# A change to a kernel

A Trainium2 kernel in raw Bass. Each change is traced through the code before it is run; then its result is given, and at the end why.

## The inputs

The reference program's inputs, by name, type and shape:

~~~text
L0_attn_x: float32 [4, 1024, 256]
L0_attn_Wqkvg: float32 [1024, 256]
L0_attn_bqkvg: float32 [1024]
L0_attn_wave_frequency: float32 [16]
L0_attn_wave_damping: float32 [16]
L0_attn_wave_phase: float32 [16]
L0_attn_field_coupling: float32 [16, 16]
L0_attn_Wout: float32 [256, 256]
L0_attn_bout: float32 [256]
L0_ffn_w_gate: float32 [704, 256]
L0_ffn_w_up: float32 [704, 256]
L0_ffn_w_down: float32 [256, 704]
L1_attn_w_qkv: float32 [256, 768]
L1_attn_w_out: float32 [256, 256]
L1_attn_b_out: float32 [256]
L1_ffn_Wr: float32 [256, 8]
L1_ffn_Wg: float32 [8, 256, 512]
L1_ffn_Wu: float32 [8, 256, 512]
L1_ffn_Wd: float32 [8, 512, 256]
L1_ffn_Sg: float32 [256, 512]
L1_ffn_Su: float32 [256, 512]
L1_ffn_Sd: float32 [512, 256]
~~~

## The kernel

This version passes the check below. Parts that the changes do not touch are left out, as marked.

~~~python
import concourse.bass as bass
from concourse import mybir
from contextlib import ExitStack
F32 = mybir.dt.float32
F32R = mybir.dt.float32r
BF16, F16 = mybir.dt.bfloat16, mybir.dt.float16
U32, U16 = mybir.dt.uint32, mybir.dt.uint16
ALU = mybir.AluOpType
ACT = mybir.ActivationFunctionType
AX = mybir.AxisListType
P = 128
B, N, D = 4, 1024, 256
T = B * N
NT = T // P
TB = N // P
KD = D // P
NCH = T // 512
CH = 512
HEADS, G = 16, 512
HD = D // HEADS
LAST = G - 2
# ... lines 22 to 25 left out
C_ID, C_IOTA, C_CAUSAL, C_CHAN = 0, 128, 640, 896
C_HALF = 912
C_EPS = 920
C_TRI, C_ONE, C_DOWN = 928, 1056, 1184
C_TOKEN = 1192
C_END = 1224
FF = 704
FFP = 768
# ... lines 34 to 41 left out
GROUPS = ((DIRECT, 8),) + tuple((i, min(i + 4, NE)) for i in range(8, NE, 4))
STAGES = 6
PARTS = 2 * (2 * KD * EH + EH // P * D) // (2 * D)
SLOTS = 3
AHEAD = 2
RX = 6
ORDER = ((0, 1, 6, 7, 4, 5, 2, 3), (4, 5, 2, 3, 0, 1, 6, 7))
COLUMN = (0, 1, 6, 7, 2, 3, 4, 5)
FEATURE = ((1, 5, 3), (3, 5, 1))
NP = NT // 2
EARLY_AT = 76 * 1024
TOP = 133 * 1024
BLK = 16
BELOW_ONE = 1 - 2.0 ** -24
MAGIC = 1.0625 * 2.0 ** 22
XB, HB = 2 * D // BLK, 2 * FF // BLK
# ... lines 58 to 63 stand in the diff
    return c // 2 * 3 + h if isinstance(c, int) else (c - h) + (c - h) // 2 + h
def build(nc, cst, xT, x, wqkvgT, wave_cols, bias_cols, coupling_rows, woutT, bout, wgu_rows, wd_rows, wqk_T, wo_rows, bo, wr, experts, out):
    ctx = ExitStack()
    with ctx:
# ... lines 68 to 72 left out
            t = nc.alloc_sbuf_tensor_at(name, shape, dt, offset=base + place["at"])
# ... lines 74 to 76 left out
        def sem(name):
            return ctx.enter_context(nc.semaphore(name))
        arena = ctx.enter_context(nc.sbuf_tensor("arena", [P, 206 * 1024 // 4], F32))
        base = nc.sbuf_base - 206 * 1024
        PS = ctx.enter_context(nc.psum_tensor("PS", [P, 8, 512], F32))
        X = sb("X", [P, NT, D])
        C = sb("C", [P, C_END])
        ident = C[:, C_ID:C_ID + P]
        st6 = sb("st6", [P, 8, 6])
        mv = sb("mv", [P, 8, 2])
# ... lines 87 to 95 left out
        xraw = sb("xraw", [P, 2, KD, CH])
        xh, xl = sb("xh", [P, 2, KD, CH], F32R), sb("xl", [P, 2, KD, CH], F32R)
        eq, rq, eg, ek, rk = (sb(n, [P, 2, CH]) for n in ("eq", "rq", "eg", "ek", "rk"))
        qf, kf = sb("qf", [P, 2, CH]), sb("kf", [P, 2, CH])
        features_end = place["at"]
        MC = sb("MC", [P, KD, D])
        we = [sb("we_0", [P, 2 * FFP])]
        QG = sb("QG", [P, KD, 2, N])
        DEP = sb("DEP", [P, KD, CH])
        dsum = sb("dsum", [P, KD, 2])
        cosA, sinA, cosB, sinB = (sb(n, [P, KD, CH]) for n in ("cosA", "sinA", "cosB", "sinB"))
        F1, F2, S1, S2 = (sb(n, [P, KD, CH]) for n in ("F1", "F2", "S1", "S2"))
        Y = sb("Y", [P, KD, CH])
        y_end = place["at"]
        wm, wes = sb("wm", [P, 2 * FFP], BF16), sb("wes", [P, 2, 2 * FFP // BLK])
        place["at"] = y_end + 4 * KD * CH
        gcol = sb("gcol", [P, KD])
        wave_at = place["at"] + 4 * KD * N
        Wv = sb("Wv", [P, 2, KD, N])
# ... lines 115 to 118 left out
        wc = sb("wc", [P, 3, KD])
        bc = sb("bc", [P, 8])
        nbc = sb("nbc", [P, 2])
        ob, obr = sb("ob", [2, D]), sb("obr", [2, 2, D], F32R)
        onr = sb("onr", [2, P], F32R)
        nmr = sb("nmr", [P, 8])
        sm = sb("sm", [P, 24, KD])
# ... lines 126 to 197 left out
        inner = [nc.alloc_sbuf_tensor_at(f"inner{c}", [P, 4, CH], F32, offset=base + place["at"] - 8 * 1024 * (3 - c)) for c in range(AHEAD)]
# ... lines 199 to 251 left out
        d_raw2 = sem("d_raw_on")
        xt_kept, d_lx, p_dev, high_part = (sem("d_" + n) for n in ("xt_kept", "lx", "p_dev", "high_part"))
        (ld_c, ld_wq, ld_wc, ld_x, ld_wo, ld_cp, ld_x0, ld_x1, s_out) = (
            sem(n) for n in ("ld_c", "ld_wq", "ld_wc", "ld_x", "ld_wo", "ld_cp", "ld_x0", "ld_x1", "s_out"))
        ld_xc = (ld_x0, ld_x1)
        (wq_hi, wq_lo, x_hi, x_lo, proj, act_q, dve_a, dve_v, act_s, dve_s, turns_done, pe_s) = (
            sem(n) for n in ("wq_hi", "wq_lo", "x_hi", "x_lo", "proj", "act_q", "dve_a", "dve_v",
                             "act_s", "dve_s", "turns_done", "pe_s"))
# ... lines 260 to 266 stand in the diff
            hi, lo = ((WGh[:, g], WGl[:, g]) if g < 4 else
                      (WD[:, 3 * (g - 4):3 * (g - 3)].rearrange("p a c -> p (a c)"), None))
# ... lines 269 to 276 left out
        def _(sp):
            sp.dma_start(wraw[:], wqkvgT).then_inc(ld_wq, 16)
            for h in range(2):
# ... lines 280 to 289 stand in the diff
                    sp.dma_start(xraw[:, h], xT[:, :, bass.ds((2 * b + h) * CH, CH)]).then_inc(ld_xc[h], 16)
            sp.wait_ge(proj, 8 * 2 * B)
            sp.dma_start(wrow[:], wd_rows).then_inc(ld_b2, 16)
            sp.wait_ge(ln_done, B)
            sp.dma_start(cw[:, 0:2], wqk_T).then_inc(c_ld, 16)
            sp.dma_start(cw[:, 2], wo_rows).then_inc(c_ld, 16)
            sp.dma_start(ob2[:], bo.partition_broadcast(P)).then_inc(c_ld, 16)
            sp.wait_ge(b_ln, NP)
            sp.dma_start(shared_raw[:], experts[E]).then_inc(d_raw, 16)
# ... lines 299 to 332 left out
        def _(act):
# ... lines 334 to 346 left out
            act.wait_ge(dve_s, 1)
            for m in range(KD):
                act.activation(cpe[:, m], cpl[:, m], ACT.Exp, bias=cs[:, 0, m:m + 1], accum_out=cs[:, 1, m:m + 1]).then_inc(act_s, 1)
            act.wait_ge(ld_wc, 32)
            act.activation(sm[:, 0], wc[:, 1], ACT.Abs)
            act.drain()
            act.activation(sm[:, 1], sm[:, 0], ACT.Exp, scale=-1.0)
# ... lines 354 to 407 stand in the diff
                    if i % 3 == 0:
                        act.drain()
                    act.activation(deviant[:, i % 3], X[:, b * TB + i], ACT.Copy, scale=1.0 / D, accum_out=mv[:, i, 0:1])
                act.drain()
                act.activation(rstd[:], mv[:, :, 0], ACT.Copy, scale=-(D ** -0.5))
                act.drain()
            def variances(b):
                for i in range(TB):
                    if i % 3 == 0:
                        act.drain()
                    last_ = act.activation(deviant[:, i % 3], X[:, b * TB + i], ACT.Square, scale=D ** -0.5, bias=rstd[:, i:i + 1], accum_out=mv[:, i, 1:2])
                last_.then_inc(mv_done, 1)
            def attention_normalise(b):
                act.wait_ge(rs_done, b + 1)
                for i in range(TB):
                    last_ = act.activation(X[:, b * TB + i], X[:, b * TB + i], ACT.Identity, scale=rstd[:, i:i + 1], bias=nmr[:, i:i + 1])
                last_.then_inc(ln_done, 1)
# ... lines 425 to 444 left out
            def weights_high(g):
                act.wait_ge(wt, g + 1)
                act.activation(weights[g][0], weights[g][2], ACT.Copy).then_inc(wt_hi, 1)
            def x_size(u, par):
                act.wait_ge(xq_n, u + 1)
                act.activation(bm[:, par], bx[:, par], ACT.Abs, scale=MAGIC).then_inc(xq_m, 1)
            def h_size(v, par):
# ... lines 452 to 460 stand in the diff
            act.preload_act_table(ACT.Silu)
            weights_high(3)
            def x_high(u, par):
                act.wait_ge(xt, u + 1)
                wait(act, gu, 2 * (u - 1))
                act.activation(bxh[:, par].rearrange("p t k c -> p (t k c)"), PS[:, 4], ACT.Copy).then_inc(xt_hi, 1)
# ... lines 467 to 475 left out
            def normalise(v, par):
                act.wait_ge(b_rs, v + 1)
                for i in range(2):
                    last_ = act.activation(X[:, 2 * v + i], X[:, 2 * v + i], ACT.Identity, scale=brs[:, par, i:i + 1], bias=bnm[:, par, i:i + 1])
                last_.then_inc(b_ln, 1)
            def step(u, par):
# ... lines 482 to 491 left out
                if live(u, 1, NP + 1):
# ... lines 493 to 498 stand in the diff
            attention_normalise(1)
# ... lines 500 to 512 stand in the diff
            step(NP - 2, 0)
            step(NP - 1, 1)
            act.wait_ge(c_ld, 48)
            act.activation(cwh[:].rearrange("p a k c -> p (a k c)"), cw[:].rearrange("p a k c -> p (a k c)"), ACT.Copy).then_inc(c_whi, 1)
            def fold_high():
                for j in range(2):
                    act.wait_ge(c_wp, j + 1)
                    act.activation(QKh[:, j].rearrange("p k c -> p (k c)"), PS[:, 2 + j], ACT.Copy, scale=(SCALE, 1.0)[j]).then_inc(c_whi, 1)
# ... lines 521 to 544 left out
            def normalise_chunk(c, h):
                act.wait_ge(c_rs, c + 1)
                for i in range(4):
                    last_ = act.activation(X[:, 4 * c + i], X[:, 4 * c + i], ACT.Identity, scale=crs[:, h, i:i + 1], bias=cnm[:, h, i:i + 1])
# ... lines 549 to 693 left out
        def _(pool):
# ... lines 695 to 704 left out
            def inverse_deviation(b):
                pool.wait_ge(mv_done, b + 1)
                wait(pool, ln_done, b)
                pool.tensor_tensor(rstd[:], mv[:, :, 1], C[:, C_EPS:C_EPS + TB], ALU.add)
                pool.tensor_tensor(nmr[:], zrow[:, 0:TB], mv[:, :, 0], ALU.subtract)
                pool.drain()
                pool.tensor_tensor(rstd[:], rstd[:], C[:, C_HALF:C_HALF + TB], ALU.pow)
                pool.drain()
                pool.tensor_tensor(nmr[:], nmr[:], rstd[:], ALU.mult).then_inc(rs_done, 1)
            with pool.Fori(1, B - 1) as b:
                inverse_deviation(b - 1)
            def dequantise(dst, x_, s_, n, done):
                pool.tensor_tensor(dst.rearrange("p (b e) -> p b e", e=BLK), x_.rearrange("p (b e) -> p b e", e=BLK),
                                   s_.unsqueeze(2).to_broadcast([P, n // BLK, BLK]), ALU.mult).then_inc(done, 1)
            def x_grid(u, par):
                pool.wait_ge(xq_a, u + 1)
# ... lines 721 to 727 stand in the diff
                wait(pool, ht, 2 * v - 2)
                for i in range(2):
                    half = slice(i * FF, (i + 1) * FF)
# ... lines 731 to 741 left out
            def step(u, par):
                if live(u, -1, NP - 2):
                    x_grid(u + 2, par)
                if live(u, 3, NP + 3):
                    deviation(u - 3, 1 - par)
# ... lines 747 to 759 stand in the diff
            for u in range(NP - 2, NP + 1):
                step(u, u % 2)
            pool.wait_ge(c_ld, 48)
            def add_bias(c, h):
                pool.wait_ge(c_xt, c + 1)
                rows = X[:, bass.ds(4 * c, 4)]
                pool.tensor_tensor(rows, rows, ob2[:, :].unsqueeze(1).to_broadcast([P, 4, D]), ALU.add).then_inc(c_bias, 1)
# ... lines 767 to 800 left out
            def split_part(e, n):
                place_, half, cols = (e + 2) % SLOTS, n % 2, slice(n // 2 * 2 * D, (n // 2 + 1) * 2 * D)
# ... lines 803 to 805 left out
                else:
                    pool.wait_ge(high_part, PARTS // 2 * (e - 2) + n // 2 + 1)
                    last_ = pool.tensor_tensor(lo, raw, hi.bitcast(F32), ALU.subtract)
# ... lines 809 to 813 left out
            def keep(g):
                first, end = GROUPS[g]
# ... lines 816 to 870 left out
            def deviation4(n, first, end, strips=slice(0, 4), done=d_rs):
                chunks, width = slice(first, end), strips.stop - strips.start
                eps, half = (C[:, at:at + width].unsqueeze(1).to_broadcast([P, end - first, width]) for at in (C_EPS, C_HALF))
# ... lines 874 to 896 left out
        def _(dve):
# ... lines 898 to 925 left out
            dve.tensor_scalar(S1[:], F1[:], ROUND, ROUND, ALU.add, ALU.subtract)
            dve.drain()
# ... lines 928 to 954 stand in the diff
                    dve.scalar_tensor_tensor(qf[:, m], eq[:, m], 1.0, rq[:, m], ALU.min, ALU.add).then_inc(dve_a, 1)
            def keys(c):
# ... lines 957 to 1019 stand in the diff
                dve.drain()
                dve.reciprocal(sm[:, 12], sm[:, 12])
# ... lines 1022 to 1060 stand in the diff
                dve.tensor_tensor(dsum[:, :, 0:1], dsum[:, :, 0:1], DEP[:, :, G - 1:G], ALU.add)
                for S in (S1, S2):
                    dve.tensor_tensor(S[:, :, spare], S[:, :, before], sm[:, 18].unsqueeze(2), ALU.mult)
# ... lines 1064 to 1072 left out
                dve.tensor_tensor(F1[:, :, last], S1[:, :, last], cosB[:, :, last], ALU.mult)
                dve.tensor_tensor(F2[:, :, last], S2[:, :, last], sinB[:, :, last], ALU.mult)
                dve.drain()
# ... lines 1076 to 1090 stand in the diff
                dve.wait_ge(ld_x, 16)
                for i in range(first, end):
# ... lines 1093 to 1107 stand in the diff
                dve.tensor_reduce(s_, blocks(src), AX.X, ALU.max, apply_absolute_value=True)
            def scales(s_, inv):
# ... lines 1110 to 1117 left out
            def to_grid(x_, m_, done):
                dve.scalar_tensor_tensor(x_, m_, MAGIC, x_, ALU.max, ALU.add)
                dve.drain()
                dve.scalar_tensor_tensor(x_, m_, MAGIC, x_, ALU.max, ALU.subtract).then_inc(done, 1)
# ... lines 1122 to 1134 left out
            def h_scaled(v, par):
                over_scale(hx[:, par], hv[:].rearrange("p i c -> p (i c)"), qinv[:, XB:], q_scaled)
# ... lines 1137 to 1181 stand in the diff
            dve.wait_ge(ln_done, 1)
# ... lines 1183 to 1190 stand in the diff
            weights_low(3)
            def x_low(u, par):
                dve.wait_ge(xt_hi, u + 1)
                dve.tensor_tensor(bxl[:, par].rearrange("p t k c -> p (t k c)"), PS[:, 4],
                                  bxh[:, par].rearrange("p t k c -> p (t k c)").bitcast(F32), ALU.subtract).then_inc(xt_lo, 1)
            def residual(v):
                wait(dve, b_rs, v - 1)
                dve.wait_ge(down, 2 * v + 2)
                rows = X[:, bass.ds(2 * v, 2)]
                dve.tensor_tensor(rows, PS[:, 7].rearrange("p (t d) -> p t d", d=D), rows, ALU.add).then_inc(b_sum, 1)
            def statistics(v, par):
# ... lines 1202 to 1205 left out
                for i in range(2):
                    last_ = dve.bn_aggr(bmv[:, par, i], st6[:, i])
                last_.then_inc(b_mv, 1)
# ... lines 1209 to 1212 left out
            def step(u, par, weights=False):
                has_x, has_h = live(u, -1, NP - 2), live(u, 1, NP + 1)
# ... lines 1215 to 1220 stand in the diff
                    part = slice(0 if has_x else XB, XB + HB if has_h else XB)
                    scales(qsc[:, par, part], qinv[:, part])
                if has_x:
                    x_scaled(u + 2, par)
                if has_h:
                    h_scaled(u - 1, 1 - par)
# ... lines 1227 to 1233 stand in the diff
                    to_grid(wq1[:], wq2[:], q_grid)
                if live(u, 3, NP + 3):
                    residual(u - 3)
# ... lines 1237 to 1245 left out
            dve.wait_ge(ld_b2, 16)
            largest(wsc[:], wrow[:])
# ... lines 1248 to 1260 stand in the diff
            step(NP - 1, 1)
            dve.wait_ge(c_whi, 1)
            dve.tensor_tensor(cwl[:].rearrange("p a k c -> p (a k c)"), cw[:].rearrange("p a k c -> p (a k c)"),
                              cwh[:].rearrange("p a k c -> p (a k c)").bitcast(F32), ALU.subtract).then_inc(c_wlo, 1)
            def fold_low():
                for j in range(2):
                    dve.wait_ge(c_whi, j + 2)
                    dve.scalar_tensor_tensor(QKl[:, j].rearrange("p k c -> p (k c)"), PS[:, 2 + j], (SCALE, 1.0)[j],
                                             QKh[:, j].rearrange("p k c -> p (k c)").bitcast(F32), ALU.mult, ALU.subtract).then_inc(c_wlo, 1)
            step_pair = step
            def x_low(c, h):
                dve.wait_ge(c_xhi, halves(c, h) + 1)
                dve.tensor_tensor(XTl[:, h, :, P:], PS[:, 0:2], XTh[:, h, :, P:].bitcast(F32), ALU.subtract).then_inc(c_xlo, 1)
                if h == 1:
                    dve.tensor_copy(XTl[:, 1, :, 0:P], XTl[:, 0, :, CH:].bitcast(F32)).then_inc(c_xlo, 1)
# ... lines 1276 to 1307 left out
            def statistics_chunk(c, h):
# ... lines 1309 to 1311 left out
                for i in range(4):
                    last_ = dve.bn_aggr(cmv[:, h, i], st6[:, i])
# ... lines 1314 to 1347 left out
            def x_low(n, h, rows):
                dve.wait_ge(d_xhi, n + 1)
                dve.tensor_tensor(DTl[:, h], rows, DTh[:, h].bitcast(F32), ALU.subtract).then_inc(d_xlo, 1)
# ... lines 1351 to 1493 left out
            def gated(c, part):
                if part == 0:
                    dve.wait_ge(d_gr[c], 16 * (8 if c < NCH - 1 else 4))
                dve.drain()
                for t in range(2 * (part % 2), 2 * (part % 2) + 2):
                    at = 4 * c + t
                    dve.scalar_tensor_tensor(X[:, at], gathered[c][:, part // 2, t], gate[:, part // 2, at:at + 1], X[:, at], ALU.mult, ALU.add)
# ... lines 1501 to 1586 left out
            dve.tensor_scalar(X[:, at], X[:, at], rstd4[:, last, 3:4], nmr4[:, last, 3:4], ALU.mult, ALU.add).then_inc(d_last, 1)
        @block.tensor
        def _(pe):
            def three(out_, wh, wl, vh, vl, first, last_):
# ... lines 1591 to 1600 stand in the diff
                        wait(pe, (act_q, act_g, act_k)[j // 2], KD * (c - 1) + j % 2 + 1)
# ... lines 1602 to 1623 stand in the diff
                    mm.then_inc(proj, 1)
            def couple(b, c, first=0, end=CH):
                pe.wait_ge(mix_scaled, KD)
                for m in range(KD):
                    pe.wait_ge(act_q, KD * c + m + 1)
                    for k in range(KD):
                        mm = pe.matmul(PS[:, m, first:end], MC[:, k, m * P:(m + 1) * P], Y[:, k, first:end], start=k == 0, stop=k == KD - 1)
                    mm.then_inc(coup, 1)
# ... lines 1632 to 1648 left out
            for k in range(KD):
                pe.wait_ge(act_q, k + 1)
                for m in range(KD):
                    t = pe.transpose(PS[:, k, m * P:(m + 1) * P], QG[:, m, 1, CH + k * P:CH + (k + 1) * P], ident)
                t.then_inc(pe_s, 1)
# ... lines 1654 to 1662 stand in the diff
                    out_project(b - 1)
            def weights_transpose(g):
# ... lines 1665 to 1668 left out
                for j in range(6):
                    if g < 4:
                        src = we[g // 2][:, j * D + (g % 2) * P:j * D + (g % 2 + 1) * P]
                    else:
                        i = 3 * (g - 4) + j // 2
# ... lines 1674 to 1680 stand in the diff
            out_project(B - 2, 0, TB // 2)
# ... lines 1682 to 1689 stand in the diff
            out_bias(2 * B - 1)
            out_project(B - 1, 0, TB // 2 - 1)
            pe.wait_ge(w_tail, KD * B)
            out_project(B - 1, TB // 2 - 1, TB // 2)
# ... lines 1694 to 1700 stand in the diff
                wait(pe, xt_lo, u)
# ... lines 1702 to 1729 left out
            def step(u, par):
                if live(u, 0, NP):
                    gate_up(u, par, 0)
                if live(u, -1, NP - 1):
                    x_transpose(u + 1)
                if live(u, 3, NP + 3):
                    down_(u - 3, 1)
                if live(u, 2, NP + 2):
                    h_transpose(u - 2, par, 0)
                if live(u, 0, NP):
                    gate_up(u, par, 1)
                if live(u, 2, NP + 2):
                    down_(u - 2, 0)
                    h_transpose(u - 2, par, 1)
# ... lines 1744 to 1775 left out
            def queries(c, h):
                pe.wait_ge(c_xlo, halves(c, h) + 1)
                wait(pe, c_res, 4 * (c - 1))
                if c == 0:
                    pe.wait_ge(c_wlo, 3)
                for m in range(KD):
                    for k in range(KD):
                        mm = three(PS[:, 2 + m], QKh[:, 0, k, m * P:(m + 1) * P], QKl[:, 0, k, m * P:(m + 1) * P],
                                   XTh[:, h, k, P:], XTl[:, h, k, P:], k == 0, k == KD - 1)
                mm.then_inc(c_y, 1)
            def values(c, h):
                if not isinstance(c, int) or c + 1 < NCH:
                    pe.wait_ge(c_xlo, halves(c + 1, 1 - h) + 1)
                for w in range(4):
                    for k in range(KD):
                        at = slice(P + w * P, 2 * P + w * P)
                        mm = three(PS[:, w // 2, (w % 2) * D:(w % 2 + 1) * D], XTh[:, h, k, at], XTl[:, h, k, at],
                                   QKh[:, 1, k], QKl[:, 1, k], k == 0, k == KD - 1)
                mm.then_inc(c_z, 1)
# ... lines 1795 to 1825 left out
            def step(c, h):
                if live(c, 0, NCH):
                    if c == 0:
                        pe.wait_ge(c_bias, 1)
                    scores(c, h)
                if live(c, -2, NCH - 2):
                    x_transpose(c + 2, h)
                if live(c, -1, NCH - 1):
                    queries(c + 1, 1 - h)
                if live(c, 0, NCH):
                    p_transpose(c)
                if live(c, -1, NCH - 1):
                    values(c + 1, 1 - h)
                if live(c, 0, NCH):
                    outputs(c, h)
# ... lines 1841 to 2045 left out
        xT=by_channel(x.T),
# ... lines 2047 to 2076 left out
~~~

## The check

Each version is built for the chip and then run in the instruction-level simulator with its race detector on. The run must end, and the outputs must be finite and agree with the reference within bounds. A version can fail by a data race, a semaphore race, a deadlock, NaN or inf, wrong values, a read of memory that it has not written, or a refusal by the build. The simulator fills memory that was never written with NaN and refuses most reads of bytes that still belong to an earlier tile. The race detector takes semaphore waits and drains, with what follows from them, as order. Queue order serves between TensorE's matmuls and transposes, except in the row-tile case below; on another engine it does not order a compute instruction's write after an earlier compute instruction's read, whatever the distance. It also counts as data races, when nothing orders them, two engines on one PSUM bank and 32-partition quadrant, reads included; two matmuls from different row tiles of one tiling mode into one bank and quadrant; and two Pool instructions in which different Q7 cores both read or both write the same 16 partitions, the cores being counted from each operand's start partition. A wait on an engine's compute instruction covers its earlier compute instructions. Most reads of SBUF or PSUM bytes last written under another tensor's name are refused, padding included.

## Change 1, to the kernel above

~~~diff
--- before.py
+++ after.py
@@ -58,6 +58,10 @@
 def wait(eng, sem, n):
     if not isinstance(n, int) or n > 0:
         eng.wait_ge(sem, n)
+def order(c):
+    return (0, 1, 4, 5, 2, 3, 6, 7) if c == 2 else ORDER[c % 2]
+def coupled(b):
+    return 2 * (b + (b > 0))
 def live(u, first, end):
     return not isinstance(u, int) or first <= u < end
 def halves(c, h):
@@ -260,7 +264,6 @@
         (mix_set, kernel_set, mix_scaled, y_sum, coup, wave0, w_tail, oproj, ob_rows, ln_sum, ln_done) = (
             sem(n) for n in ("mix_set", "kernel_set", "mix_scaled", "y_sum", "coup", "wave0", "w_tail",
                              "oproj", "ob_rows", "ln_sum", "ln_done"))
-        dve_r = sem("dve_r")
         mv_done, rs_done, act_g, act_k = sem("mv_done"), sem("rs_done"), sem("act_g"), sem("act_k")
         weights = []
         for g in range(6):
@@ -280,10 +283,16 @@
                 sp.dma_start(xraw[:, h], xT[:, :, h * CH:(h + 1) * CH]).then_inc(ld_xc[h], 16)
             sp.dma_start(woraw[:], woutT).then_inc(ld_wo, 16)
             sp.dma_start(ob[:], bout.partition_broadcast(2)).then_inc(ld_wo, 16)
+            sp.wait_ge(x_hi, 1)
+            sp.wait_ge(x_lo, 1)
+            sp.dma_start(xraw[:, 0], xT[:, :, 2 * CH:3 * CH]).then_inc(ld_xc[0], 16)
             sp.dma_start(X[:], x).then_inc(ld_x, 16)
+            sp.wait_ge(x_hi, 2)
+            sp.wait_ge(x_lo, 2)
+            sp.dma_start(xraw[:, 1], xT[:, :, 3 * CH:4 * CH]).then_inc(ld_xc[1], 16)
             sp.dma_start(we[0][:], wgu_rows[:, 0]).then_inc(ld_b, 16)
             sp.dma_start(we[1][:], wgu_rows[:, 1]).then_inc(ld_b, 16)
-            with sp.Fori(1, B) as b:
+            with sp.Fori(2, B) as b:
                 for h in range(2):
                     sp.wait_ge(x_hi, 2 * b + h - 1)
                     sp.wait_ge(x_lo, 2 * b + h - 1)
@@ -354,54 +363,56 @@
             act.activation(sm[:, 2], wc[:, 1], ACT.Exp)
             act.drain()
             act.activation(sm[:, 3], sm[:, 1], ACT.Ln, bias=1.0).then_inc(act_s, 1)
-            def features(b, h, rectify=True):
-                c = 2 * b + h
-                for j in ORDER[h]:
-                    if j >= 6:
-                        continue
-                    m = j % 2
-                    act.wait_ge(proj, 8 * c + ORDER[h].index(j) + 1)
-                    wait(act, dve_a, 6 * (c - 1) + FEATURE[1 - h][j // 2] + m)
-                    ps = PS[:, j]
-                    if j < 2:
-                        exp_ = act.activation(eq[:, m], ps, ACT.Exp, bias=bc[:, j:j + 1])
-                        if rectify:
-                            act.activation(rq[:, m], ps, ACT.Relu, bias=bc[:, j:j + 1]).then_inc(act_q, 1)
-                        else:
-                            exp_.then_inc(act_q, 1)
-                    elif j < 4:
-                        act.activation(eg[:, m], ps, ACT.Tanh, bias=nbc[:, m:m + 1], scale=0.5).then_inc(act_g, 1)
-                    else:
-                        exp_ = act.activation(ek[:, m], ps, ACT.Exp, bias=bc[:, j - 2:j - 1])
-                        if rectify:
-                            act.activation(rk[:, m], ps, ACT.Relu, bias=bc[:, j - 2:j - 1]).then_inc(act_k, 1)
-                        else:
-                            exp_.then_inc(act_k, 1)
-                if not isinstance(b, int) or b < B - 1:
+            def feature(c, j):
+                m = j % 2
+                act.wait_ge(proj, 8 * c + order(c).index(j) + 1)
+                wait(act, dve_a, 6 * (c - 1) + FEATURE[1 - c % 2][j // 2] + m)
+                ps = PS[:, j]
+                if j < 2:
+                    act.activation(eq[:, m], ps, ACT.Exp, bias=bc[:, j:j + 1])
+                    act.activation(rq[:, m], ps, ACT.Relu, bias=bc[:, j:j + 1]).then_inc(act_q, 1)
+                elif j < 4:
+                    act.activation(eg[:, m], ps, ACT.Tanh, bias=nbc[:, m:m + 1], scale=0.5).then_inc(act_g, 1)
+                else:
+                    act.activation(ek[:, m], ps, ACT.Exp, bias=bc[:, j - 2:j - 1])
+                    act.activation(rk[:, m], ps, ACT.Relu, bias=bc[:, j - 2:j - 1]).then_inc(act_k, 1)
+            def next_high(b, h):
+                if b < B - 1:
                     act.wait_ge(ld_xc[h], 16 * (b + 2))
-                    act.wait_ge(proj, 8 * (c + 1))
+                    act.wait_ge(proj, 8 * (2 * b + h + 1))
                     act.activation(xh[:, h], xraw[:, h], ACT.Copy).then_inc(x_hi, 1)
+            def features(b, h):
+                for j in order(2 * b + h):
+                    if j < 6:
+                        feature(2 * b + h, j)
+                next_high(b, h)
             features(0, 0)
             for k in range(KD):
                 act.wait_ge(pe_s, k + 1)
                 act.activation(MC[:, k], PS[:, k, 0:D], ACT.Copy).then_inc(act_s, 1)
-            act.wait_ge(dve_s, 3)
-            for m in range(KD):
-                act.activation(Wv[:, 0, m, 0:CH], C[:, C_IOTA:C_IOTA + CH], ACT.Exp, scale=sm[:, 8, m:m + 1]).then_inc(act_s, 1)
             for i, (cos_, sin_, turns) in enumerate(TABLES):
                 act.wait_ge(turns_done, i + 1)
                 for m in range(KD):
                     act.activation(sin_[:, m], turns[:, m], ACT.Sin, bias=sm[:, 15, m:m + 1], scale=-TWO_PI).then_inc(act_s, 1)
                 for m in range(KD):
                     act.activation(cos_[:, m], cos_[:, m], ACT.Sin, bias=sm[:, 14, m:m + 1], scale=-TWO_PI).then_inc(act_s, 1)
-            features(0, 1, rectify=False)
+            for j in (0, 1, 4, 5):
+                feature(1, j)
+            act.wait_ge(dve_s, 3)
+            for m in range(KD):
+                act.activation(Wv[:, 0, m, 0:CH], C[:, C_IOTA:C_IOTA + CH], ACT.Exp, scale=sm[:, 8, m:m + 1]).then_inc(act_s, 1)
+            for j in (2, 3):
+                feature(1, j)
             act.wait_ge(kernel_set, KD)
             for m in range(KD):
                 act.activation(Wv[:, 0, m, CH:], Wv[:, 0, m, 0:CH], ACT.Abs, accum_out=sm[:, 12, m:m + 1]).then_inc(act_s, 1)
+            next_high(0, 1)
             def wave(b, par):
+                ahead = b == 0 or b == B - 1
+                first = LAST if ahead else LAST + 1
                 for m in range(KD):
-                    act.wait_ge(wave0, KD * b + m + 1)
-                    act.activation(Wv[:, par, m, LAST + 1:], QG[:, m, par, LAST + 1:], ACT.Copy, scale=gcol[:, m:m + 1]).then_inc(w_tail, 1)
+                    act.wait_ge(wave0, coupled(b) + KD * ahead + m + 1)
+                    act.activation(Wv[:, par, m, first:], QG[:, m, par, first:], ACT.Copy, scale=gcol[:, m:m + 1]).then_inc(w_tail, 1)
             def means(b):
                 act.wait_ge(ln_sum, TB // 2 * (b + 1))
                 for i in range(TB):
@@ -452,9 +463,7 @@
                 act.wait_ge(q_scaled, v + 4)
                 act.activation(hm[:, par], hx[:, par], ACT.Abs, scale=MAGIC).then_inc(q_sized, 1)
             weights_high(0)
-            for m in range(KD):
-                act.wait_ge(wave0, KD * B + m + 1)
-                act.activation(Wv[:, (B - 1) % 2, m, LAST:], QG[:, m, (B - 1) % 2, LAST:], ACT.Copy, scale=gcol[:, m:m + 1]).then_inc(w_tail, 1)
+            wave(B - 1, 1)
             weights_high(1)
             x_size(0, 0)
             weights_high(2)
@@ -493,6 +502,8 @@
                     h_size(u - 1, 1 - par)
                 if live(u, 2, NP + 2):
                     h_high(2 * u - 4, 0)
+                if isinstance(u, int) and (u == 0 or u == 2):
+                    means(2 + u // 2)
                 if live(u, 0, NP):
                     gate_up(2 * u + 1, 1)
             step(-1, 1)
@@ -500,13 +511,15 @@
             act.wait_ge(q_scaled, 3)
             act.activation(wq2[:], wq1[:], ACT.Abs, scale=MAGIC).then_inc(q_sized, 1)
             step(0, 0)
-            attention_normalise(2)
+            variances(2)
             step(1, 1)
             weights_high(4)
             weights_high(5)
+            attention_normalise(2)
+            step(2, 0)
+            variances(3)
+            step(3, 1)
             attention_normalise(3)
-            step(2, 0)
-            step(3, 1)
             with act.Fori(2, NP // 2 - 1) as r:
                 step(2 * r, 0)
                 step(2 * r + 1, 1)
@@ -721,7 +734,7 @@
                 wait(pool, xt, u)
                 dequantise(bq[:], bx[:, par], qsc[:, par, 0:XB], 2 * D, xq_b)
             x_grid(0, 0)
-            pool.wait_ge(y_sum, B + 1)
+            pool.wait_ge(y_sum, B + 2)
             pool.memset(hq[:, :, :, FF:], 0.0)
             def h_grid(v, par):
                 pool.wait_ge(q_grid, v + 4)
@@ -747,13 +760,14 @@
                 if live(u, 1, NP + 1):
                     h_grid(u - 1, 1 - par)
             step(-1, 1)
-            inverse_deviation(B - 2)
             step(0, 0)
             pool.wait_ge(q_grid, 3)
             dequantise(wrow[:], wq1[:], wsc[:], 2 * FFP, wq_b)
+            inverse_deviation(B - 2)
+            step(1, 1)
+            step(2, 0)
             inverse_deviation(B - 1)
-            for u in range(1, 4):
-                step(u, u % 2)
+            step(3, 1)
             with pool.Fori(2, NP // 2 - 1) as r:
                 step(2 * r, 0)
                 step(2 * r + 1, 1)
@@ -928,27 +942,37 @@
             dve.tensor_tensor(F1[:], F1[:], S1[:], ALU.subtract)
             dve.wait_ge(act_s, 2)
             dve.reciprocal(cs[:, 2], cs[:, 1]).then_inc(dve_s, 1)
+            dve.wait_ge(act_s, 3)
+            dve.tensor_scalar(sm[:, 9], sm[:, 1], 1.0, -1.0, ALU.add, ALU.add)
+            dve.tensor_scalar(sm[:, 18], sm[:, 2], 1.0, None, ALU.add)
+            dve.tensor_tensor(sm[:, 19], sm[:, 3], sm[:, 1], ALU.mult)
+            dve.tensor_scalar(sm[:, 22], wc[:, 1], 0.0, None, ALU.max)
             dve.drain()
             for m in range(KD):
                 dve.scalar_tensor_tensor(Wv[:, 0, m, 0:CH], iota, sm[:, 5, m:m + 1], F1[:, m], ALU.mult, ALU.add)
+            dve.tensor_scalar(sm[:, 10], sm[:, 9], 0.0, None, ALU.is_equal)
+            dve.reciprocal(sm[:, 18], sm[:, 18])
             dve.drain()
             dve.tensor_scalar(F2[:], Wv[:, 0, :, 0:CH], ROUND, None, ALU.add)
             for m in range(KD):
                 dve.tensor_scalar(S1[:, m], Wv[:, 0, m, 0:CH], sm[:, 17, m:m + 1], None, ALU.add)
+            dve.tensor_tensor(sm[:, 9], sm[:, 9], sm[:, 10], ALU.add)
+            dve.tensor_tensor(sm[:, 10], sm[:, 10], sm[:, 1], ALU.mult)
             dve.drain()
             dve.scalar_tensor_tensor(F2[:], F2[:], ROUND, Wv[:, 0, :, 0:CH], ALU.subtract, ALU.subtract)
             dve.tensor_scalar(S2[:], S1[:], ROUND, None, ALU.add)
+            dve.reciprocal(sm[:, 9], sm[:, 9])
+            dve.tensor_tensor(sm[:, 22], sm[:, 22], sm[:, 10], ALU.add)
             dve.drain()
             dve.scalar_tensor_tensor(S2[:], S2[:], ROUND, S1[:], ALU.subtract, ALU.subtract)
+            dve.tensor_tensor(sm[:, 19], sm[:, 19], sm[:, 9], ALU.mult)
             split_low(0, 1)
             dve.drain()
             for cos_, _, turns in TABLES:
                 dve.tensor_scalar(cos_[:].bitcast(U32), turns[:].bitcast(U32), 0x7FFFFFFF, None, ALU.bitwise_and).then_inc(turns_done, 1)
-            def rectified(j, r_, done, at):
-                for m in range(KD):
-                    dve.wait_ge(done, KD + m + 1)
-                    dve.tensor_scalar(r_[:, m], PS[:, j + m], bc[:, at + m:at + m + 1], 0.0, ALU.add, ALU.max).then_inc(dve_r, 1)
-                dve.drain()
+            dve.tensor_tensor(sm[:, 8], sm[:, 22], sm[:, 19], ALU.add)
+            dve.drain()
+            dve.tensor_scalar(sm[:, 8], sm[:, 8], -1.0, None, ALU.mult).then_inc(dve_s, 1)
             def queries(c):
                 for m in range(KD):
                     dve.wait_ge(act_q, KD * c + m + 1)
@@ -957,63 +981,34 @@
                 for m in range(KD):
                     dve.wait_ge(act_k, KD * c + m + 1)
                     dve.scalar_tensor_tensor(kf[:, m], ek[:, m], 1.0, rk[:, m], ALU.min, ALU.add).then_inc(dve_a, 1)
+            def gated(c, par):
+                tok = slice(c % 2 * CH, (c % 2 + 1) * CH)
+                dve.drain()
+                for m in range(KD):
+                    dve.wait_ge(act_g, KD * c + m + 1)
+                    dve.scalar_tensor_tensor(QG[:, m, par, tok], eg[:, m], 1.0, qf[:, m], ALU.add, ALU.mult).then_inc(dve_a, 1)
+            def values(c):
+                for m in range(KD):
+                    dve.wait_ge(proj, 8 * c + order(c).index(6 + m) + 1)
+                    if c % 2 == 0:
+                        dve.scalar_tensor_tensor(DEP[:, m], PS[:, 6 + m], bc[:, 4 + m:5 + m], kf[:, m],
+                                                 ALU.add, ALU.mult).then_inc(dve_v, 1)
+                    else:
+                        dve.scalar_tensor_tensor(kf[:, m], PS[:, 6 + m], bc[:, 4 + m:5 + m], kf[:, m],
+                                                 ALU.add, ALU.mult, accum_out=dsum[:, m, 0:1]).then_inc(dve_v, 1)
             def half(b, par, h):
                 c = 2 * b + h
-                tok = slice(h * CH, (h + 1) * CH)
                 if h == 0:
                     queries(c)
                     keys(c)
                 else:
                     keys(c)
                     queries(c)
-                dve.drain()
-                for m in range(KD):
-                    dve.wait_ge(act_g, KD * c + m + 1)
-                    dve.scalar_tensor_tensor(QG[:, m, par, tok], eg[:, m], 1.0, qf[:, m], ALU.add, ALU.mult).then_inc(dve_a, 1)
-                for m in range(KD):
-                    dve.wait_ge(proj, 8 * c + ORDER[h].index(6 + m) + 1)
-                    if h == 0:
-                        dve.scalar_tensor_tensor(DEP[:, m], PS[:, 6 + m], bc[:, 4 + m:5 + m], kf[:, m],
-                                                 ALU.add, ALU.mult).then_inc(dve_v, 1)
-                    else:
-                        dve.scalar_tensor_tensor(kf[:, m], PS[:, 6 + m], bc[:, 4 + m:5 + m], kf[:, m],
-                                                 ALU.add, ALU.mult, accum_out=dsum[:, m, 0:1]).then_inc(dve_v, 1)
-                dve.drain()
-            dve.wait_ge(act_s, 3)
-            dve.tensor_scalar(sm[:, 9], sm[:, 1], 1.0, -1.0, ALU.add, ALU.add)
-            dve.tensor_scalar(sm[:, 18], sm[:, 2], 1.0, None, ALU.add)
-            dve.tensor_tensor(sm[:, 19], sm[:, 3], sm[:, 1], ALU.mult)
-            dve.tensor_scalar(sm[:, 22], wc[:, 1], 0.0, None, ALU.max)
-            dve.drain()
-            dve.tensor_scalar(sm[:, 10], sm[:, 9], 0.0, None, ALU.is_equal)
-            dve.reciprocal(sm[:, 18], sm[:, 18])
-            dve.drain()
-            dve.tensor_tensor(sm[:, 9], sm[:, 9], sm[:, 10], ALU.add)
-            dve.tensor_tensor(sm[:, 10], sm[:, 10], sm[:, 1], ALU.mult)
-            dve.drain()
-            dve.reciprocal(sm[:, 9], sm[:, 9])
-            dve.tensor_tensor(sm[:, 22], sm[:, 22], sm[:, 10], ALU.add)
-            dve.drain()
-            dve.tensor_tensor(sm[:, 19], sm[:, 19], sm[:, 9], ALU.mult)
-            dve.drain()
-            dve.tensor_tensor(sm[:, 8], sm[:, 22], sm[:, 19], ALU.add)
-            dve.drain()
-            dve.tensor_scalar(sm[:, 8], sm[:, 8], -1.0, None, ALU.mult).then_inc(dve_s, 1)
+                gated(c, par)
+                values(c)
+                dve.drain()
             half(0, 0, 0)
             split_low(1, 0)
-            dve.wait_ge(ld_wo, 32)
-            dve.tensor_copy(onr[:], C[0:2, C_ONE:C_ONE + P])
-            dve.tensor_copy(obr[:, 1], ob[:])
-            dve.drain()
-            dve.tensor_tensor(obr[:, 0], ob[:], obr[:, 1].bitcast(F32), ALU.subtract)
-            dve.drain()
-            dve.tensor_copy(obr[0:1, 0], ob[0:1, :]).then_inc(ob_rows, 1)
-            rectified(4, rk, act_k, 2)
-            for m in range(KD):
-                dve.wait_ge(act_s, 14 + m)
-                dve.tensor_tensor(Wv[:, 0, m, 0:CH], Wv[:, 0, m, 0:CH], cosB[:, m], ALU.mult).then_inc(kernel_set, 1)
-            rectified(0, rq, act_q, 0)
-            half(0, 0, 1)
             def mix_scale():
                 dve.wait_ge(act_s, 17)
                 dve.tensor_scalar(sm[:, 12], sm[:, 12], 1e-8, None, ALU.max)
@@ -1022,39 +1017,28 @@
                 dve.drain()
                 for k in range(KD):
                     dve.tensor_scalar(MC[:, k], MC[:, k], sm[:, 12, k:k + 1], 0.5, ALU.mult, ALU.mult).then_inc(mix_scaled, 1)
-            def conv(b):
-                dve.drain()
-                dve.tensor_tensor(dsum[:, :, 0:1], dsum[:, :, 0:1], DEP[:, :, G - 1:G], ALU.add)
-                dve.drain()
-                dve.tensor_tensor(DEP[:, :, LAST:LAST + 1], DEP[:, :, LAST:LAST + 1], dsum[:, :, 0:1], ALU.add)
-                dve.drain()
+            def recurrences():
                 dve.tensor_tensor(F1[:], DEP[:], cosA[:], ALU.mult)
                 dve.tensor_tensor(F2[:], DEP[:], sinA[:], ALU.mult)
                 dve.drain()
                 for S, F in ((S1, F1), (S2, F2)):
                     for m in range(KD):
                         dve.tensor_tensor_scan(S[:, m], sm[:, 18, m:m + 1].to_broadcast([P, CH]), F[:, m], 0.0, ALU.mult, ALU.add)
-                if b == 0:
-                    mix_scale()
-                else:
-                    residual(b - 1)
+            def rotate():
                 dve.drain()
                 dve.tensor_tensor(F1[:], S1[:], cosB[:], ALU.mult)
                 dve.tensor_tensor(F2[:], S2[:], sinB[:], ALU.mult)
                 dve.drain()
                 dve.tensor_tensor(Y[:], F1[:], F2[:], ALU.add).then_inc(y_sum, 1)
-            def conv_ahead(b):
-                dve.tensor_tensor(F1[:], DEP[:], cosA[:], ALU.mult)
-                dve.tensor_tensor(F2[:], DEP[:], sinA[:], ALU.mult)
-                dve.drain()
-                for S, F in ((S1, F1), (S2, F2)):
-                    for m in range(KD):
-                        dve.tensor_tensor_scan(S[:, m], sm[:, 18, m:m + 1].to_broadcast([P, CH]), F[:, m], 0.0, ALU.mult, ALU.add)
-                dve.drain()
-                dve.tensor_tensor(F1[:], S1[:], cosB[:], ALU.mult)
-                dve.tensor_tensor(F2[:], S2[:], sinB[:], ALU.mult)
-                dve.drain()
-                dve.tensor_tensor(Y[:], F1[:], F2[:], ALU.add).then_inc(y_sum, 1)
+            def conv(b):
+                dve.drain()
+                dve.tensor_tensor(dsum[:, :, 0:1], dsum[:, :, 0:1], DEP[:, :, G - 1:G], ALU.add)
+                dve.drain()
+                dve.tensor_tensor(DEP[:, :, LAST:LAST + 1], DEP[:, :, LAST:LAST + 1], dsum[:, :, 0:1], ALU.add)
+                dve.drain()
+                recurrences()
+                residual(b - 1)
+                rotate()
             def conv_last_column():
                 last, before, spare = (slice(i, i + 1) for i in (LAST, LAST - 1, LAST + 1))
                 dve.drain()
@@ -1076,15 +1060,15 @@
                 dve.tensor_tensor(Y[:, :, last], F1[:, :, last], F2[:, :, last], ALU.add).then_inc(y_sum, 1)
             def wave_ahead(b, par):
                 for m in range(KD):
-                    dve.wait_ge(coup, KD * b + m + 1)
+                    dve.wait_ge(coup, coupled(b) + m + 1)
                     dve.tensor_tensor(Wv[:, par, m, 0:LAST], PS[:, m, 0:LAST], QG[:, m, par, 0:LAST], ALU.mult).then_inc(wave0, 1)
             def wave_last_column(b):
                 for m in range(KD):
-                    dve.wait_ge(coup, KD * (b + 1) + m + 1)
+                    dve.wait_ge(coup, coupled(b) + KD + m + 1)
                     dve.tensor_copy(gcol[:, m:m + 1], PS[:, m, LAST:LAST + 1]).then_inc(wave0, 1)
             def wave(b, par):
                 for m in range(KD):
-                    dve.wait_ge(coup, KD * b + m + 1)
+                    dve.wait_ge(coup, coupled(b) + m + 1)
                     dve.tensor_copy(gcol[:, m:m + 1], PS[:, m, LAST:LAST + 1])
                     dve.tensor_tensor(Wv[:, par, m, 0:LAST + 1], PS[:, m, 0:LAST + 1], QG[:, m, par, 0:LAST + 1], ALU.mult).then_inc(wave0, 1)
             def residual(b, first=0, end=TB // 2):
@@ -1093,15 +1077,6 @@
                     dve.wait_ge(oproj, TB * b + 2 * i + 2)
                     rows = X[:, bass.ds(b * TB + 2 * i, 2)]
                     dve.tensor_tensor(rows, PS[:, 2 + i].rearrange("p (t d) -> p t d", d=D), rows, ALU.add).then_inc(ln_sum, 1)
-            def attention_statistics(b):
-                dve.drain()
-                for i in range(TB):
-                    dve.bn_stats(st6[:, i], X[:, b * TB + i])
-                wait(dve, rs_done, b)
-                dve.drain()
-                for i in range(TB):
-                    last_ = dve.bn_aggr(mv[:, i], st6[:, i])
-                last_.then_inc(mv_done, 1)
             def blocks(v):
                 return v.rearrange("p (b e) -> p b e", e=BLK)
             def largest(s_, src):
@@ -1137,45 +1112,69 @@
             def h_to_grid(v, par):
                 dve.wait_ge(q_sized, v + 4)
                 to_grid(hx[:, par], hm[:, par], q_grid)
-            def early_scaled(g):
+            def early_largest(g):
                 dve.wait_ge(ld_b, 16 * (g + 1))
                 largest(wes[:, g], we[g][:])
+            def early_scaled(g):
                 scales(wes[:, g], wei[:])
                 over_scale(we[g][:], we[g][:], wei[:], q_scaled)
-            def early_to_grid(g):
-                dve.wait_ge(q_sized, g + 1)
-                to_grid(we[g][:], wm[:], q_grid)
+            def early_dequantised(g):
                 dve.drain()
                 dve.tensor_tensor(blocks(we[g][:]), blocks(we[g][:]), wes[:, g].unsqueeze(2).to_broadcast([P, 2 * FFP // BLK, BLK]),
                                   ALU.mult).then_inc(wq_b, 1)
             def weights_low(g):
                 dve.wait_ge(wt_hi, g + 1)
                 dve.tensor_tensor(weights[g][1], weights[g][2], weights[g][0].bitcast(F32), ALU.subtract).then_inc(wt_lo, 1)
-            conv(0)
+            recurrences()
+            keys(1)
+            dve.drain()
+            values(1)
+            for m in range(KD):
+                dve.wait_ge(act_s, 14 + m)
+                dve.tensor_tensor(Wv[:, 0, m, 0:CH], Wv[:, 0, m, 0:CH], cosB[:, m], ALU.mult).then_inc(kernel_set, 1)
+            rotate()
+            queries(1)
+            gated(1, 0)
+            mix_scale()
+            conv_last_column()
             split_low(1, 1)
+            dve.wait_ge(ld_wo, 32)
+            dve.tensor_copy(onr[:], C[0:2, C_ONE:C_ONE + P])
+            dve.tensor_copy(obr[:, 1], ob[:])
+            dve.drain()
+            dve.tensor_tensor(obr[:, 0], ob[:], obr[:, 1].bitcast(F32), ALU.subtract)
+            dve.drain()
+            dve.tensor_copy(obr[0:1, 0], ob[0:1, :]).then_inc(ob_rows, 1)
             half(1, 1, 0)
+            wave_ahead(0, 0)
             split_low(2, 0)
-            wave(0, 0)
+            early_largest(0)
+            wave_last_column(0)
             early_scaled(0)
             half(1, 1, 1)
             conv(1)
             split_low(2, 1)
-            early_to_grid(0)
+            dve.wait_ge(q_sized, 1)
+            to_grid(we[0][:], wm[:], q_grid)
+            early_dequantised(0)
             half(2, 0, 0)
             split_low(3, 0)
             wave(1, 1)
+            early_largest(1)
             early_scaled(1)
             half(2, 0, 1)
             conv(2)
             split_low(3, 1)
-            early_to_grid(1)
             half(3, 1, 0)
             wave(2, 0)
-            conv_ahead(3)
+            recurrences()
+            rotate()
             half(3, 1, 1)
             conv_last_column()
             wave_ahead(3, 1)
             residual(2, 0, 2)
+            dve.wait_ge(q_sized, 2)
+            to_grid(we[1][:], wm[:], q_grid)
             weights_low(0)
             residual(2, 2, 4)
             wave_last_column(3)
@@ -1183,8 +1182,8 @@
             x_largest(0, 0)
             scales(qsc[:, 0, 0:XB], qinv[:, 0:XB])
             x_scaled(0, 0)
+            early_dequantised(1)
             weights_low(1)
-            attention_statistics(2)
             x_to_grid(0, 0)
             weights_low(2)
             residual(3)
@@ -1215,6 +1214,8 @@
                 if has_h:
                     dve.drain()
                     h_largest(u - 1, 1 - par)
+                if isinstance(u, int) and u == -1:
+                    x_low(0, 0)
                 if has_x:
                     x_largest(u + 2, par)
                 if has_x or has_h:
@@ -1227,7 +1228,7 @@
                 if live(u, 0, NP):
                     dve.drain()
                     hidden(2 * u, 0)
-                if live(u, -1, NP - 1):
+                if live(u, 0, NP - 1):
                     x_low(u + 1, 1 - par)
                 if weights:
                     dve.wait_ge(q_sized, 3)
@@ -1248,13 +1249,14 @@
             scales(wsc[:], winv[:])
             over_scale(wq1[:], wrow[:], winv[:], q_scaled)
             step(0, 0, weights=True)
-            attention_statistics(B - 1)
             step(1, 1)
-            dve.wait_ge(ln_done, B - 1)
+            dve.wait_ge(ln_done, 2)
             step(2, 0)
             step(3, 1)
+            step(4, 0)
+            step(5, 1)
             dve.wait_ge(ln_done, B)
-            with dve.Fori(2, NP // 2 - 1) as r:
+            with dve.Fori(3, NP // 2 - 1) as r:
                 step(2 * r, 0)
                 step(2 * r + 1, 1)
             step(NP - 2, 0)
@@ -1591,10 +1593,10 @@
                 pe.matmul(out_, wh, vh, start=first, stop=False)
                 pe.matmul(out_, wh, vl, start=False, stop=False)
                 return pe.matmul(out_, wl, vh, start=False, stop=last_)
-            def project(b, h):
+            def project(b, h, blocks=slice(0, 8)):
                 c = 2 * b + h
                 pe.wait_ge(x_hi, c + 1)
-                for j in ORDER[h]:
+                for j in order(c)[blocks]:
                     o = COLUMN[j]
                     cols = slice(o * P, (o + 1) * P)
                     if j < 6:
@@ -1602,22 +1604,19 @@
                     else:
                         wait(pe, dve_v, KD * (c - 1) + j - 5)
                     if h == 1 and j < 2:
-                        wait(pe, wave0, KD * (b - 1) + j + 1)
                         if b == 0:
                             pe.wait_ge(act_s, 4 + j)
-                    if c == 2 and j < 2:
-                        pe.wait_ge(dve_r, KD + j + 1)
-                    if c == 2 and 4 <= j < 6:
-                        pe.wait_ge(dve_r, j - 3)
+                        else:
+                            pe.wait_ge(wave0, coupled(b) - KD + j + 1)
                     if h == 0 and 2 <= j < 6:
                         wait(pe, ln_sum, TB // 2 * (b - 1))
                     for k in range(KD):
                         pe.matmul(PS[:, j], WQh[:, k, cols], xh[:, h, k], start=k == 0, stop=False)
                     for k in range(KD):
-                        if j == ORDER[0][0] and c == 0:
+                        if j == order(0)[0] and c == 0:
                             pe.wait_ge(wq_lo, k + 1)
                         pe.matmul(PS[:, j], WQl[:, k, cols], xh[:, h, k], start=False, stop=False)
-                    if j == ORDER[h][0]:
+                    if j == order(c)[0]:
                         pe.wait_ge(x_lo, c + 1)
                     for k in range(KD):
                         mm = pe.matmul(PS[:, j], WQh[:, k, cols], xl[:, h, k], start=False, stop=k == KD - 1)
@@ -1654,9 +1653,16 @@
             project(0, 1)
             for b in range(1, B):
                 project(b, 0)
-                pe.wait_ge(y_sum, b)
-                couple(b - 1, 2 * b)
-                project(b, 1)
+                pe.wait_ge(y_sum, b + (b > 1))
+                couple(b - 1, 2 * b, 0, LAST if b == 1 else CH)
+                if b == 1:
+                    project(1, 1, slice(0, 4))
+                    pe.wait_ge(y_sum, 2)
+                    pe.wait_ge(wave0, KD)
+                    couple(0, 2, LAST, CH)
+                    project(1, 1, slice(4, 8))
+                else:
+                    project(b, 1)
                 if b < B - 1:
                     out_bias(2 * b + 1)
                     pe.wait_ge(w_tail, KD * b)
@@ -1674,7 +1680,7 @@
                         src = wrow[:, (j % 2) * FFP + i * P:(j % 2) * FFP + (i + 1) * P]
                     t = pe.transpose(weights[g][2][:, j * P:(j + 1) * P], src, ident)
                 t.then_inc(wt, 1)
-            pe.wait_ge(y_sum, B)
+            pe.wait_ge(y_sum, B + 1)
             couple(B - 1, 2 * B - 1, 0, LAST)
             out_bias(2 * B - 1)
             pe.wait_ge(w_tail, KD * (B - 1))
@@ -1682,8 +1688,8 @@
             pe.wait_ge(dve_v, KD * 2 * B)
             weights_transpose(0)
             out_project(B - 2, TB // 2, TB)
-            pe.wait_ge(y_sum, B + 1)
-            pe.wait_ge(wave0, KD * B)
+            pe.wait_ge(y_sum, B + 2)
+            pe.wait_ge(wave0, coupled(B - 1) + KD)
             couple(B - 1, 2 * B - 1, LAST, CH)
             weights_transpose(1)
             pe.wait_ge(ln_sum, TB // 2 * (B - 1))
@@ -1694,7 +1700,7 @@
             weights_transpose(2)
             out_project(B - 1, TB // 2, TB)
             weights_transpose(3)
-            pe.wait_ge(wave0, KD * (B + 1))
+            pe.wait_ge(wave0, coupled(B - 1) + 2 * KD)
             pe.wait_ge(ln_sum, TB // 2 * B)
             def x_transpose(u):
                 pe.wait_ge(xq_b, u + 1)
~~~

### Trace

1. Hunks in order.
- Helpers `order(c)` and `coupled(b)`; `dve_r` removed.
- SP: the second xraw pair is loaded before the loop, which now starts at 2 (`ld_xc`, `x_hi`, `x_lo`).
- ACT: `features` is split into `feature` and `next_high`; the Sin tables move ahead of the first Wv Exp; `wave` takes an early column for b = 0 and 3; batches 2 and 3 get `means`/`variances` on ACT.
- Pool: `y_sum` wait B + 2; both `inverse_deviation` calls move.
- DVE: the sm chain moves up; `rectified` is removed; `recurrences`, `rotate`, `gated` and `values` are split out; batch 0 uses `conv_last_column`; `attention_statistics` is removed; the early weights and `x_low(0, 0)` move; the `ln_done` waits move.
- PE: `order`, a split `couple(0)`, new `wave0` and `y_sum` counts.

2. SP. Does the reload of xraw[:, 0] order behind its readers? It waits `x_hi` 1 and `x_lo` 1, the two readers of chunk 0; xraw[:, 1] waits 2 and 2. The loop at b = 2 waits 2·2 + 0 − 1 = 3, then 4, and loads chunks 4 and 5. `next_high(0, h)` waits `ld_xc[h]` 32, which is two DMAs. The counts agree.

3. `act_s` counts on ACT. Exps of cpe: 1, 2. Ln: 3. MC copies: 4, 5. Table A: `sin_` 6, 7 and `cos_` 8, 9. Table B: 10 to 13 (the four named tables form two pairs, and the later constants fit that). Wv Exp: 14, 15. Wv Abs: 16, 17. The DVE's `act_s, 14 + m` before the kernel product then covers Wv[:, 0, m] and, as a later instruction of the same engine, all of table B. `mix_scale` waits 17, so it has both accumulators. PE's `act_s, 4 + j` is still the MC copies.

4. `dve_s`: the wait for 3 is met by `sm[:, 8]`, now computed before `half(0, 0, 0)`. The chain sm 9, 10, 18, 19, 22 has a drain between each producer and consumer: 9 → 10 → sum → reciprocal → product → sum. It holds.

5. `dve_a`. Chunk 0 gives 1 to 6. For chunk 1 the order is keys 7, 8, queries 9, 10, gated 11, 12. ACT for c = 2 waits 6 + 3 = 9 for queries, 6 + 1 = 7 for keys and 6 + 5 = 11 for the gate. These match FEATURE[1].

6. Batch 0 on PE, searched for a cycle. `project(0, 1)` needs chunk 0's act counts and `act_s` 4, 5. ACT's `feature(1, 0)` waits `proj` 8 + 4 + 1 = 13, which PE reaches. `values(1)` waits `proj` 15, 16. `project(1, 0)` takes 0, 1, 4, 5, 2, 3, and its j = 2 needs `act_g` 3, given after the Wv Exps, whose own wait is for `dve_s` 3. `couple(0, 2, 0, LAST)` needs `y_sum` 1 and `act_q` 5, 6. `wave_ahead(0, 0)` waits `coup` 1, 2 and gives `wave0` 1, 2. The second couple waits `y_sum` 2 and `wave0` 2. `wave_last_column(0)` waits `coup` 3, 4 and gives `wave0` 3, 4. `project(1, 1)` at j = 0 waits 4 − 2 + 1 = 3. No cycle.

7. Later batches. `coupled` is 0, 4, 6, 8. `wave0` for b = 1 is 5, 6, for b = 2 is 7, 8, and for b = 3 is 9, 10, then 11, 12. PE waits coupled(3) + 2 = 10 and 8 + 4 = 12. `y_sum` ends at 1 + 1 + 1 + 1 + 2 = 6 = B + 2. All agree.

8. What orders the first reads of cosA and sinA? The reader is now the first line of `recurrences()`: `dve.tensor_tensor(F1[:], DEP[:], cosA[:], ALU.mult)`, followed by the same with sinA into F2. The writers are ACT's Sin activations, `act_s` 6 to 9. Formerly `conv(0)` came after `dve.wait_ge(act_s, 14 + m)`. Now the calls run `half(0, 0, 0)`, `split_low(1, 0)`, `recurrences()`, and only then `keys(1)` and the wait for `act_s` 14.

9. Could another wait cover it? The DVE's waits from `act_s` 3 up to there, apart from any in `split_low`, are: `act_s` 3; `act_q` 1, 2; `act_k` 1, 2; `act_g` 1, 2; and `proj` 7, 8 in `values(0)`. ACT gives all those features in `features(0, 0)`, before the MC copies and the tables. PE's `proj` 8 does not depend on the tables either. `recurrences` itself holds no wait before the reads.

10. Could `split_low(1, 0)` close it? Its body is left out. The copy it must follow is chunk 2's `x_hi`, count 3. That is `next_high(0, 0)`, the last line of `features(0, 0)`, again ahead of the tables. The same function is called as `split_low(0, 1)` before `turns_done` is incremented at all; a fixed wait there for table A would block the engine. Nothing printed orders the Sins before the read.

11. The other direction: ACT waits `turns_done`, which orders the bit operations before the Sins, not the Sins before the read. A DVE drain empties the DVE, not ACT. The engines have separate streams and meet only through semaphores, as the Trainium skill's architecture overview states. So ACT's write of cosA and sinA and the DVE's read are unordered. Also, the DVE prepares rounded turns in F2 and S2; if those are the `turns` of TABLES (its definition is left out), the new writes to F2 and S2 also cross ACT's reads, with table B's Sins still pending.

12. Is cosB in `rotate()` safe? It runs after `act_s` 14 and 15, so it is ordered. `mix_scale` is safe as well. The gap is confined to `recurrences()` for batch 0.

13. Remaining places. `means(2)` sits in ACT's step 0, `variances(2)` after it, and Pool's `inverse_deviation(2)` follows its step 0 work, so `mv_done` 3 leads to `rs_done` 3 and then `attention_normalise(2)`. No cycle is seen. DVE steps 4 and 5 read tile pairs 6 and 7, rows 12 to 15 of X, which are batch 1, so `ln_done` 2 suffices; step 6 comes after `ln_done` B.

14. Weighing. The semaphore counts were carried through consistently and no deadlock appears. The unordered pair on cosA and sinA lies on the straight path of the first batch, and the detector goes by waits rather than timing, so it should be met on every schedule, before any output is compared. Wrong values could follow from the same gap but would come later. The forecast is a data race between ACT's Sin table writes and the DVE's products in the first `recurrences()`.

Verdict before the run: it fails with a data race (chance of passing: 7 in 100).

### Result

The version failed with a data race.

~~~text
RaceCondition: Single-core race (core 0)
READ(cosA_72) without proper synchronization with prior op WRITE(cosA_72) which is Activation instruction #30, but this READ is only synchronized with Activation instructions through #25.
Prior Instruction I-417 : ACT Activation out=[dt.float32@cosA_72_set:[[1024, 128], [1, 512]]] in=[dt.float32@cosA_72_set:[[1024, 128], [1, 512]], dt.float32@sm_94_set+28:[[48, 128], [1, 1]], -6.283185, 0] func=ActivationFunctionType.Sin  update:S[act_s]++1
Current Instruction I-2798 : DVE TensorTensor out=[dt.float32@F1_76_set:[[1024, 128], [1, 1024]]] in=[dt.float32@DEP_70_set:[[1024, 128], [1, 1024]], dt.float32@cosA_72_set:[[1024, 128], [1, 1024]]] op=AluOpType.mult 
~~~

## Trying a fix

Steps 8 to 11 found this. Activation #30 is table A's first cosine Sin, `act_s` 8; DVE I-2798 is the first product in `recurrences()`. The likely bound #25 is `next_high(0, 0)`. The repair must supply `act_s` 13, covering both tables and the likely turns reads of F2 and S2.

~~~diff
--- before.py
+++ after.py
@@ -1126,4 +1126,5 @@
                 dve.wait_ge(wt_hi, g + 1)
                 dve.tensor_tensor(weights[g][1], weights[g][2], weights[g][0].bitcast(F32), ALU.subtract).then_inc(wt_lo, 1)
+            dve.wait_ge(act_s, 13)
             recurrences()
             keys(1)
~~~

Count 13 is the last Sin of table B, so cosA and sinA are written and the turns are read before F1, F2, S1 and S2 are rewritten. ACT reaches it using `turns_done` and `pe_s`, neither of which needs the later DVE code, so no cycle arises. The remaining risk is a second fault hidden behind this first one, perhaps in the left-out wave calls or the memory shared by `deviant`. Chance of passing: 83 in 100.

The patched version passed the check.

The run confirms that the wait for `act_s` 13 removes the race with no deadlock or wrong values; the patched version was not run on a chip. The fault is cured, with more order than the reported race needs: 9 covers cosA and sinA, and by the trace's counts the last read of the turns is 11, so the repair did not have to supply 13. That the turns lie in F2 and S2 rests on left-out lines, and no run tested it alone. Counting back from #30 through the printed lines makes #25 `next_high(0, 0)`; that `split_low(1, 0)` waits for it rests on left-out lines.

## Why change 1 failed

A wait on an engine's compute instruction covers its earlier compute instructions, so a count below the Sins orders nothing about them; the check's rule on waits and drains decides this. In the passing kernel `conv(0)` followed `dve.wait_ge(act_s, 14 + m)`, which covered the tables.

A chip could be harmed: the Trainium skill's architecture overview says that engines run in parallel and synchronise only through semaphores, so DVE could read cosines not yet computed (not run).

The trace in hindsight. Step 8 decided it, with steps 9 to 11 excluding cover. Step 9 has a false detail: it says "`proj` 7, 8 in `values(0)`", but `order(0).index(6)` is 2, so the waits are `proj` 3 and 4. The finding is unaffected. Among the recounted numbers that hold are `act_s` 6 to 17, `wave0` 12 and `y_sum` 6.

Step 10 rested on the left-out body of `split_low`; the message's #25 agrees with its `x_hi` 3. Step 11's further hazard, on F2 and S2, rests on the left-out TABLES, and the message does not name it. The patched version orders it too, since 13 precedes both rewrites, but its pass does not show whether the hazard was real. The pass settles the doubts about later counts and deadlock for the simulator.

To carry over. When a call moves above other code on its engine, list the semaphore waits it used to follow, and check that each table it reads, and each scratch buffer it overwrites while another engine may still be reading, is covered by a wait at the new place.
